# Reordering of the steps in the second half of the main loop body of the banded attention path, with a new PSUM bank assignment for the last head-group pair

A Trainium2 kernel in Tile, reviewed for correctness before it was run.

## The reference

~~~python
import numpy as np
import jax
import jax.numpy as jnp
def _softmax(x, axis=-1):
    return jax.nn.softmax(x, axis=axis)
def _gelu(x):
    return jax.nn.gelu(x, approximate=True)
def _silu(x):
    return jax.nn.silu(x)
def _sigmoid(x):
    return jax.nn.sigmoid(x)
def _layernorm(x, axis=-1, eps=1e-05):
    m = jnp.mean(x, axis=axis, keepdims=True)
    v = jnp.var(x, axis=axis, keepdims=True)
    return (x - m) / jnp.sqrt(v + eps)
def _scatter_add(tgt, idx, src, axis=0):
    return tgt.at[idx].add(src)
def _segment_sum(src, seg, n):
    return jax.ops.segment_sum(src, seg, n)
kernel_name = 'mk_sandwich_d1_jaxref_r2_320b6b'
def setup_inputs(seed: int=0):
    np.random.seed(seed)
    _w = jnp.asarray
    def _L0_attn_setup():
        import jax, jax.numpy as jnp
        import numpy as np
        D_MODEL = 512
        NUM_HEADS = 16
        HEAD_DIM = D_MODEL // NUM_HEADS
        ALPHA = 1.0
        key = jax.random.key(seed)
        ks = jax.random.split(key, 9)
        B, T, D = (2, 1024, D_MODEL)
        s = 1.0 / np.sqrt(D)
        inp = {'x': jax.random.normal(ks[0], (B, T, D), dtype=jnp.float32), 'Wq': jax.random.uniform(ks[1], (D, D), jnp.float32, -s, s), 'bq': jax.random.uniform(ks[2], (D,), jnp.float32, -s, s), 'Wk': jax.random.uniform(ks[3], (D, D), jnp.float32, -s, s), 'bk': jax.random.uniform(ks[4], (D,), jnp.float32, -s, s), 'Wv': jax.random.uniform(ks[5], (D, D), jnp.float32, -s, s), 'bv': jax.random.uniform(ks[6], (D,), jnp.float32, -s, s), 'Wo': jax.random.uniform(ks[7], (D, D), jnp.float32, -s, s), 'bo': jax.random.uniform(ks[8], (D,), jnp.float32, -s, s)}
        return inp
    _L0_attn_in = _L0_attn_setup()
    def _L0_ffn_setup():
        import jax, jax.numpy as jnp
        import numpy as np
        IN_FEATURES = 512
        ACT_BITS = 4
        def _hadamard(size: int) -> np.ndarray:
            h = np.array([[1.0]], dtype=np.float64)
            while h.shape[0] < size:
                h = np.block([[h, h], [h, -h]])
            return (h / np.sqrt(size)).astype(np.float32)
        def _quantize_activations(x, bits=ACT_BITS):
            pos = 2 ** (bits - 1) - 1
            neg = 2 ** (bits - 1)
            scale = jnp.clip(jnp.max(jnp.abs(jax.lax.stop_gradient(x)), axis=-1, keepdims=True), 1e-05) / pos
            q = jnp.clip(jnp.round(x / scale), -neg, pos) * scale
            return x + jax.lax.stop_gradient(q - x)
        def _ternary_quantize_ste(w):
            scale = jnp.clip(jnp.mean(jnp.abs(jax.lax.stop_gradient(w)), axis=1, keepdims=True), 1e-05)
            n = w / scale
            tern = jnp.where(n > 0.5, 1.0, jnp.where(n < -0.5, -1.0, 0.0))
            q = tern * scale
            return w + jax.lax.stop_gradient(q - w)
        key = jax.random.key(seed)
        k1, k2 = jax.random.split(key)
        x = jax.random.normal(k1, (8, 4096, IN_FEATURES), dtype=jnp.float32)
        bound = 1.0 / np.sqrt(IN_FEATURES)
        weight = jax.random.uniform(k2, (512, IN_FEATURES), dtype=jnp.float32, minval=-bound, maxval=bound)
        return {'x': x, 'weight': weight}
    _L0_ffn_in = _L0_ffn_setup()
    _d = {'L0_attn_x': _L0_attn_in['x'], 'L0_attn_Wq': _L0_attn_in['Wq'], 'L0_attn_bq': _L0_attn_in['bq'], 'L0_attn_Wk': _L0_attn_in['Wk'], 'L0_attn_bk': _L0_attn_in['bk'], 'L0_attn_Wv': _L0_attn_in['Wv'], 'L0_attn_bv': _L0_attn_in['bv'], 'L0_attn_Wo': _L0_attn_in['Wo'], 'L0_attn_bo': _L0_attn_in['bo'], 'L0_ffn_weight': _L0_ffn_in['weight']}
    _x0 = _d['L0_attn_x']
    _d['L0_attn_x'] = jax.random.normal(jax.random.fold_in(jax.random.key(seed), 1), (8, 1024, 512), dtype=_x0.dtype)
    del _x0
    return _d
def reference(L0_attn_x, L0_attn_Wq, L0_attn_bq, L0_attn_Wk, L0_attn_bk, L0_attn_Wv, L0_attn_bv, L0_attn_Wo, L0_attn_bo, L0_ffn_weight):
    def _L0_attn_ref(x, Wq, bq, Wk, bk, Wv, bv, Wo, bo):
        import jax, jax.numpy as jnp
        import numpy as np
        D_MODEL = 512
        NUM_HEADS = 16
        HEAD_DIM = D_MODEL // NUM_HEADS
        ALPHA = 1.0
        B, T, D = x.shape
        H, hd = (NUM_HEADS, HEAD_DIM)
        def split_heads(y):
            return y.reshape(B, T, H, hd).transpose(0, 2, 1, 3)
        Q = split_heads(x @ Wq.T + bq)
        K = split_heads(x @ Wk.T + bk)
        V = split_heads(x @ Wv.T + bv)
        scores = jnp.einsum('bhid,bhjd->bhij', Q, K) / jnp.sqrt(jnp.float32(hd))
        t = jnp.arange(T)
        delta = t[:, None] - t[None, :]
        causal_mask = delta < 0
        decay = jnp.where(causal_mask, 0.0, -delta.astype(jnp.float32) ** ALPHA)
        scores = jnp.where(causal_mask, -jnp.inf, scores) + decay
        attn = jax.nn.softmax(scores, axis=-1)
        out = jnp.einsum('bhij,bhjd->bhid', attn, V)
        out = out.transpose(0, 2, 1, 3).reshape(B, T, D)
        return out @ Wo.T + bo
    def _L0_ffn_ref(x, weight):
        import jax, jax.numpy as jnp
        import numpy as np
        IN_FEATURES = 512
        ACT_BITS = 4
        def _hadamard(size: int) -> np.ndarray:
            h = np.array([[1.0]], dtype=np.float64)
            while h.shape[0] < size:
                h = np.block([[h, h], [h, -h]])
            return (h / np.sqrt(size)).astype(np.float32)
        def _quantize_activations(x, bits=ACT_BITS):
            pos = 2 ** (bits - 1) - 1
            neg = 2 ** (bits - 1)
            scale = jnp.clip(jnp.max(jnp.abs(jax.lax.stop_gradient(x)), axis=-1, keepdims=True), 1e-05) / pos
            q = jnp.clip(jnp.round(x / scale), -neg, pos) * scale
            return x + jax.lax.stop_gradient(q - x)
        def _ternary_quantize_ste(w):
            scale = jnp.clip(jnp.mean(jnp.abs(jax.lax.stop_gradient(w)), axis=1, keepdims=True), 1e-05)
            n = w / scale
            tern = jnp.where(n > 0.5, 1.0, jnp.where(n < -0.5, -1.0, 0.0))
            q = tern * scale
            return w + jax.lax.stop_gradient(q - w)
        H = jnp.asarray(_hadamard(IN_FEATURES))
        xh = x @ H
        xq = _quantize_activations(xh)
        wq = _ternary_quantize_ste(weight)
        return jnp.einsum('bsi,oi->bso', xq, wq)
    x = L0_attn_x
    x = x + _layernorm(_L0_attn_ref(_layernorm(x, axis=-1), L0_attn_Wq, L0_attn_bq, L0_attn_Wk, L0_attn_bk, L0_attn_Wv, L0_attn_bv, L0_attn_Wo, L0_attn_bo), axis=-1)
    x = x + _layernorm(_L0_ffn_ref(_layernorm(x, axis=-1), L0_ffn_weight), axis=-1)
    return x
_drawn_inputs = setup_inputs
def setup_inputs(seed=0):
    import zlib
    import numpy as np
    out = dict(_drawn_inputs(seed))
    spreads = {}
    factors = {}
    for name, (base, spread) in spreads.items():
        noise = np.random.default_rng([zlib.crc32(name.encode()), seed]).standard_normal(out[name].shape)
        drawn = base * np.exp(spread * noise) if base else spread * noise
        out[name] = jnp.asarray(drawn.astype(out[name].dtype))
    for name, factor in factors.items():
        out[name] = (out[name] * factor).astype(out[name].dtype)
    return out
~~~

## The kernel before

This version passed the check below.

Parts that the change does not touch are left out, as marked.

~~~python
import math
from contextlib import ExitStack
import concourse.bass as bass
import concourse.tile as tile
from concourse import mybir
from concourse.masks import make_identity
from concourse._compat import with_exitstack
F32 = mybir.dt.float32
BF16 = mybir.dt.bfloat16
I32 = mybir.dt.int32
AF = mybir.ActivationFunctionType
ALU = mybir.AluOpType
AX = mybir.AxisListType
P = 128
B, T, D = 8, 1024, 512
H, HD = 16, 32
KD = D // P
CT = 512
NCHUNK = T // CT
TPC = CT // P
HPG = P // HD
NG = H // HPG
EPS = 1e-5
SCALE_MIN = 1e-5
QPOS = 7.0
MASKED = -3.0e38
ROUND = 12582912.0
ROOT_HD = math.sqrt(HD)
SLACK = 1.01
BAND_LIMIT = 12.5
NORM, REST = 4, 14
# ... lines 32 to 47 left out
):
    nc = tc.nc
    PSUM = bass.MemoryType.PSUM
    xf = x.rearrange("b t d -> (b t) d")
    of = out.rearrange("b t d -> (b t) d")
    const = ctx.enter_context(tc.tile_pool(name="const", bufs=1))
    ident = const.tile([P, P], F32, name="ident")
    make_identity(nc, ident)
    ident_bf = const.tile([P, P], BF16, name="ident_bf")
    nc.vector.tensor_copy(ident_bf, ident)
    neghalf = const.tile([P, TPC], F32, name="neghalf")
    nc.gpsimd.memset(neghalf, -0.5)
    round_col = const.tile([P, 1], F32, name="round_col")
    nc.gpsimd.memset(round_col, ROUND)
    half1 = const.tile([P, 1], F32, name="half1")
    nc.gpsimd.memset(half1, 0.5)
    ones = const.tile([P, P], F32, name="ones")
    nc.gpsimd.memset(ones, 1.0)
    decay_cols = const.tile([P, 2, 2], F32, name="decay_cols")
    for own in range(2):
        for h in range(2):
            nc.gpsimd.iota(
                decay_cols[:, own, h : h + 1],
                pattern=[[0, 1]],
                base=-(P // 4 + h * P // 2 + (0 if own else P)),
                channel_multiplier=1,
                allow_small_or_imprecise_dtypes=True,
            )
    nc.gpsimd.memset(decay_cols[P // 2 :, 1, 0:1], MASKED)
    head_rows = const.tile([P, HD], BF16, name="head_rows")
# ... lines 78 to 80 left out
    bq_sb = const.tile([P, KD], F32, name="bq_sb")
    bk_sb = const.tile([P, KD], F32, name="bk_sb")
    bvT_sb = const.tile([P, KD], F32, name="bvT_sb")
    had_sb = const.tile([P, P], F32, name="had_sb")
    had0_sb = const.tile([P, P], F32, name="had0_sb")
    bqk_step = const.tile([P, 2, 2], F32, name="bqk_step")
    bo2 = const.tile([P, D], F32, name="bo2")
    allmax = const.tile([P, 1], F32, name="allmax")
    nc.gpsimd.memset(allmax, 0.0)
    ternT = const.tile([P, KD, D], BF16, name="ternT")
    wscale_row = const.tile([P, D], F32, name="wscale_row")
    def rstd_of(small, var, n, name):
        r = small.tile([P, n], F32, tag=f"rstd{n}", name=name)
# ... lines 94 to 96 left out
    def stats(small, src, name):
        st = small.tile([P, 6], F32, tag="st", name=f"st_{name}")
        mv = small.tile([P, 2], F32, tag="mv", name=f"mv_{name}")
# ... lines 100 to 102 left out
    def norm_in(pools, row0, xnT, t, name):
        xc = pools.row.tile([P, D], F32, tag="xc", name=f"xc_{name}", bufs=2)
# ... lines 105 to 108 left out
        xn = pools.row.tile([P, D], F32, tag="w", name=f"xn_{name}", bufs=1)
        nmr = pools.small.tile([P, 1], F32, tag="nmr", name=f"nmr_{name}")
# ... lines 111 to 114 left out
        pt = pools.ps_m.tile([P, KD, P], F32, tag="pm", name=f"xnT_ps_{name}")
# ... lines 116 to 119 left out
    def project(pools, name, lhs, rhs):
        ps = pools.ps_m.tile([P, D], F32, tag="pm", name=f"{name}_ps")
# ... lines 122 to 132 left out
    def rest(pools, n, row0, oT, warm=(0, 0, 0), last=False, made=None, homes=("wT", "qi")):
        row, small = pools.row, pools.small
        yield
        xr = row.tile([P, D], F32, tag="u3" if last else "xr", name=f"xr_{n}", bufs=1)
        nc.sync.dma_start(xr, xf[row0, :])
        if not made:
            ps = project(pools, f"o_{n}", oT, lambda k: wo_sb[:, k, :])
        yield
        if made:
            y = made()
        else:
            y = row.tile([P, D], F32, tag="y", name=f"y_{n}", bufs=2)
# ... lines 145 to 147 left out
        ca = small.tile([P, 1], F32, tag="ca", name=f"ca_{n}")
        nc.gpsimd.tensor_scalar(ca, mva[:, 0:1], ra, -1.0, ALU.mult, ALU.mult)
        yield
        x1 = row.tile([P, D], F32, tag="x1", name=f"x1_{n}", bufs=3)
        nc.vector.scalar_tensor_tensor(x1, y, ra, xr, ALU.mult, ALU.add)
        half = D // 2
        u = row.tile([P, D], F32, tag=homes[0], name=f"u_{n}", bufs=1)
# ... lines 155 to 157 left out
        w = row.tile([P, 2, 2, P], F32, tag="w", name=f"w_{n}", bufs=1)
# ... lines 159 to 161 left out
        pt = pools.ps_m.tile([P, KD, P], F32, tag="pm", name=f"wT_ps_{n}")
# ... lines 163 to 166 left out
        wT = row.tile([P, KD, P], F32, tag=homes[0], name=f"wT_{n}", bufs=1)
        nc.scalar.copy(wT, pt)
        yield
        xh = pools.ps_m.tile([P, D], F32, tag="pm", name=f"h_{n}_ps")
        for _ in range(warm[1]):
            nc.tensor.matmul(xh[:, :P], ones, ones, start=True, stop=True)
        for k in range(KD):
            nc.tensor.matmul(
                xh[:, k * P : (k + 1) * P],
                wT[:, k, :],
                had_sb if k else had0_sb,
                start=True,
                stop=True,
            )
        var = small.tile([P, 1], F32, tag="var", name=f"var_{n}")
# ... lines 182 to 184 left out
        rb = small.tile([P, 1], F32, tag="rstd1", name=f"rstd_b_{n}")
# ... lines 186 to 188 left out
        sc = small.tile([P, 1], F32, tag="sc", name=f"sc_{n}")
# ... lines 190 to 192 left out
        isc = small.tile([P, 1], F32, tag="isc", name=f"isc_{n}")
# ... lines 194 to 196 left out
        qf = row.tile([P, D], F32, tag=homes[0], name=f"qf_{n}", bufs=1)
        nc.scalar.activation(qf, xh, AF.Identity, bias=round_col, scale=isc)
        qi = row.tile([P, D], BF16, tag=homes[1], name=f"qi_{n}", bufs=1)
        nc.vector.tensor_scalar(qi, qf, ROUND, QPOS, ALU.subtract, ALU.min)
        yield
        pq = pools.ps_m.tile([P, KD, P], BF16, tag="pm", name=f"qiT_ps_{n}")
# ... lines 203 to 206 left out
        qiT = row.tile([P, KD, P], BF16, tag=homes[1], name=f"qiT_{n}", bufs=1)
# ... lines 208 to 211 left out
        y2 = row.tile(
            [P, D], F32, tag="w" if last else "y2", name=f"y2_{n}", bufs=1 if last else 2
        )
        nc.vector.scalar_tensor_tensor(y2, acc, sc, wscale_row, ALU.mult, ALU.mult)
# ... lines 216 to 218 left out
        cc = small.tile([P, 1], F32, tag="cc", name=f"cc_{n}")
# ... lines 220 to 240 left out
    class Banks:
        def __init__(self, pool):
            self.pool, self.turn, self.named = pool, 0, None
        def tile(self, shape, dtype, tag, name):
            at, self.named = self.turn if self.named is None else self.named, None
            self.turn = (at + 1) % 3
            return self.pool.tile(shape, dtype, tag=f"{tag}{at}", name=name)
    def band():
        es = ExitStack()
        pools = Pools()
        pools.row = es.enter_context(tc.tile_pool(name="row", bufs=2))
        pools.small = es.enter_context(tc.tile_pool(name="small", bufs=4))
        big = es.enter_context(tc.tile_pool(name="big", bufs=2))
        wts = es.enter_context(tc.tile_pool(name="wts", bufs=1))
        pools.ps_m = Banks(es.enter_context(tc.tile_pool(name="ps_m", bufs=1, space=PSUM)))
        ps_s = es.enter_context(tc.tile_pool(name="ps_s", bufs=1, space=PSUM))
        ps_a = es.enter_context(tc.tile_pool(name="ps_a", bufs=1, space=PSUM))
# ... lines 258 to 264 left out
        def norm_tile(ch, t):
            if t == 0:
                ch.xnT = big.tile([P, KD, CT], F32, tag="xnT", name=f"xnT_{ch.n}")
            r0 = ch.b * T + ch.c * CT + t * P
            return norm_in(pools, slice(r0, r0 + P), ch.xnT, t, f"{ch.n}_{t}")
        def norms_of(ch, which, srcs):
            ps = pools.ps_m.tile([P, CT], F32, tag="pm", name=f"n{which}_{ch.n}")
# ... lines 272 to 276 left out
        def largest_of(ch, which, ps):
            m = small.tile([P, 1], F32, tag=f"m{which}", name=f"m{which}_{ch.n}")
            nc.vector.tensor_reduce(m, ps, AX.X, ALU.max)
            return m
        def squares(ch, which, src):
            sq = row.tile([P, KD, CT], BF16, tag="sq", name=f"sq{which}_{ch.n}", bufs=1)
# ... lines 283 to 285 left out
        HB = 2
        HW = HB * P
        class Weight:
# ... lines 289 to 292 left out
            def combine(self):
                made = []
                for i in (1, 2, 4):
                    made.append(wts.tile([P, HB, HW], F32, name=f"{self.name}_s{i}"))
# ... lines 297 to 305 left out
        class Projections:
            ORDER = (1, 2, 6, 7, 5, 3, 4)
            def __init__(self, ch, before):
# ... lines 309 to 311 left out
                ch.qT = big.tile([P, KD, CT], F32, tag="qT", name=f"qT_{ch.n}")
                ch.kT = big.tile([P, KD, CT], F32, tag="kT", name=f"kT_{ch.n}")
                ch.v = big.tile([P, TPC, D], F32, tag="v", name=f"v_{ch.n}")
            def combine(self, which, engine=nc.gpsimd):
# ... lines 316 to 318 left out
                if which == 0:
                    t = big.tile([P, KD, HB, HW], F32, tag="T", name=f"T_{self.ch.n}", bufs=1)
# ... lines 321 to 324 left out
                elif which == 1:
                    engine.tensor_tensor(self.t[:, 2], b22, b12, ALU.subtract)
                    self.parts[7] = self.t[:, 2]
                else:
                    engine.tensor_tensor(self.t[:, 3], self.t[:, 1], b21, ALU.subtract)
                    self.parts[4] = self.t[:, 3]
            def product(self):
# ... lines 332 to 336 left out
                ps = pools.ps_m.tile([P, HB, HW], F32, tag="pm", name=f"{name}_ps")
                for o in range(HB):
                    osl = slice(o * P, (o + 1) * P)
                    for i in range(HB):
                        a, b = (x, w) if kind == 2 else (w, x)
                        nc.tensor.matmul(
                            ps[:, o, :], a[:, i, osl], b[:, i, :], start=(i == 0), stop=(i == HB - 1)
                        )
                self.undrained.append((kind, which, ps, name))
            def drain(self):
# ... lines 347 to 355 left out
                if which == 1:
                    self.u = row.tile([P, HB, HW], F32, tag="u2", name=f"u2_{name}", bufs=1)
                    if kind == 2:
                        nc.scalar.copy(self.u, ps)
                    else:
                        for o in range(HB):
                            nc.scalar.activation(
# ... lines 363 to 371 left out
                elif which == 7:
                    self.u3 = row.tile([P, HB, HW], F32, tag="u3", name=f"u3_{name}", bufs=1)
                    if kind == 2:
                        nc.vector.tensor_tensor(self.u3, ps, self.u, ALU.add)
                    else:
                        for o in range(HB):
                            nc.vector.scalar_tensor_tensor(
# ... lines 379 to 388 left out
                elif which == 4:
                    nc.vector.tensor_tensor(c21, ps, self.u3, ALU.add)
                else:
                    nc.vector.tensor_tensor(c12, ps, self.u, ALU.add)
            def square(self):
                ch = self.ch
                self.sq = squares(ch, "k", ch.kT) if self.done >= 14 else squares(ch, "q", ch.qT)
            def bound(self):
                self.which = "q" if self.done < 14 else "k"
                self.norms = norms_of(self.ch, self.which, self.sq)
            def largest(self):
                if self.which == "q":
                    self.ch.mq = largest_of(self.ch, "q", self.norms)
                else:
                    self.ch.mk = largest_of(self.ch, "k", self.norms)
                    self.multiply()
            def multiply(self):
                ch, before = self.ch, self.before
                if ch.c:
                    mk = small.tile([P, 1], F32, tag="mkb", name=f"mkb_{ch.n}")
                    nc.vector.tensor_tensor(mk, ch.mk, before.mk, ALU.max)
                    mb = small.tile([P, 1], F32, tag="mb", name=f"mb_{ch.n}")
                    nc.vector.tensor_tensor(mb, ch.mq, before.mq, ALU.max)
                    nc.vector.tensor_tensor(mb, mb, mk, ALU.mult)
                    nc.vector.tensor_tensor(allmax, allmax, mb, ALU.max)
                else:
                    mk = ch.mk
                m2 = small.tile([P, 1], F32, tag="m2", name=f"m2_{ch.n}")
                nc.vector.tensor_tensor(m2, ch.mq, mk, ALU.mult)
                self.diag = diagonal(m2, ch.n)
            def shift(self, engine=nc.gpsimd):
                ch = self.ch
                shift = small.tile([P, 1], F32, tag="shift", name=f"shift_{ch.n}")
                nc.gpsimd.tensor_tensor(shift, spread_max(self.diag, ch.n), half1, ALU.pow)
                engine.tensor_scalar(shift, shift, -SLACK, -0.5, ALU.mult, ALU.add)
                engine.tensor_scalar(shift, shift, ROUND, None, ALU.add)
                engine.tensor_scalar(shift, shift, ROUND, None, ALU.subtract)
                ch.bias = small.tile([P, 2, 2], F32, tag="bias", name=f"bias_{ch.n}")
                engine.tensor_scalar(ch.bias, decay_cols, shift, None, ALU.add)
        class Output:
            def __init__(self, ch, half):
# ... lines 430 to 435 left out
            def combine(self, which):
                if which == 0:
                    self.t0 = row.tile([P, HB, P], F32, tag="t0", name=f"t0_{self.n}", bufs=1)
                    nc.gpsimd.tensor_tensor(self.t0, self.b12, self.b11, ALU.subtract)
                elif which == 1:
                    self.t1 = row.tile([P, HB, P], F32, tag="t1", name=f"t1_{self.n}", bufs=1)
# ... lines 442 to 445 left out
                    }
                else:
                    nc.vector.tensor_tensor(self.b21, self.t1, self.b21, ALU.subtract)
                    self.parts[4] = self.b21
            def products(self, *which):
                name = "_".join(map(str, which))
                ps = pools.ps_m.tile([P, 2, HW], F32, tag="pm", name=f"o{name}_{self.n}_ps")
# ... lines 453 to 462 left out
            def drain(self, which):
# ... lines 464 to 466 left out
                if which in (2, 5):
                    tt = which // 5
                    self.y[tt] = row.tile(
                        [P, D], F32, tag="y", name=f"y_{self.n}_{tt}", bufs=2
                    )
                if which == 1:
                    self.u = row.tile([P, HW], F32, tag="ou", name=f"ou_{self.n}", bufs=1)
# ... lines 474 to 476 left out
                elif which == 6:
                    add(self.u, ps, self.u, ALU.add)
                    self.u3 = row.tile([P, HW], F32, tag="ou3", name=f"ou3_{self.n}", bufs=1)
# ... lines 480 to 484 left out
                elif which == 5:
                    add(self.y[1][:, right], ps, self.u3, ALU.add)
                    add(self.u, ps, self.u, ALU.add)
                else:
                    add(self.y[1][:, left], ps, self.u, ALU.add)
        def diagonal(col, n):
            diag = row.tile([P, P], F32, tag="diag", name=f"diag_{n}", bufs=1)
            nc.vector.tensor_scalar(diag, ident, col, None, ALU.mult)
            return diag
        def spread_max(diag, n):
            ps = pools.ps_m.tile([P, P], F32, tag="pm", name=f"m_ps_{n}")
            nc.tensor.matmul(ps, ones, diag, start=True, stop=True)
            m = small.tile([P, 1], F32, tag="spread", name=f"spread_{n}")
            nc.vector.tensor_reduce(m, ps, AX.X, ALU.max)
            return m
        class Unit:
# ... lines 501 to 507 left out
            def keys(self, which):
                m = 2 * self.half + which
                return (self.before, TPC - 1) if m < 0 else (self.ch, m)
            PARTS = ((0, 0, 2 * P, P), (-1, 0, P, 0), (1, P, P, 3 * P))
            HALF = P // 2
            HALVES = (
                (0, 0, 0, 3), (0, 1, 1, 3), (1, 0, 2, 2), (-1, 1, 0, 2), (-1, 0, 0, 1), (1, 1, 3, 1),
            )
            def parts(self):
                return [p for p in self.PARTS if not (self.first and p[0] < 0)]
            def scores(self):
                ch, g = self.ch, self.g
# ... lines 520 to 537 left out
                pr = big.tile([P, HPG, 2, 2, P], F32, tag="pr", name=f"pr_{self.n}")
                s5 = s.rearrange("p h (r o c) -> p h r o c", r=2, o=2)
                for own in range(2):
                    r0 = 1 if self.first and not own else 0
                    for h in range(2):
                        cols = slice(h * P // 2, (h + 1) * P // 2)
# ... lines 544 to 549 left out
                self.pr = pr
            def mask(self):
                own = self.pr[:, :, :, 1, :]
                nc.gpsimd.affine_select(
# ... lines 554 to 561 left out
            def add_keys(self, engine=nc.gpsimd):
                self.both = big.tile([P, HPG, 2, P], F32, tag="both", name=f"both_{self.n}", bufs=1)
                pr, r0 = self.pr, 1 if self.first else 0
                engine.tensor_tensor(
                    self.both[:, :, r0:], pr[:, :, r0:, 0, :], pr[:, :, r0:, 1, :], ALU.add
# ... lines 567 to 569 left out
            def values(self):
                av = ps_a.tile([P, 2, 2 * P], F32, tag="av", name=f"av_{self.n}")
                pr = self.pr.rearrange("p h r o c -> p h (r o c)")
                parts = self.parts()
                for at_part, (which, qc, w, sc) in enumerate(parts):
                    kc, at = self.keys(which)
                    for hh in range(HPG):
# ... lines 577 to 584 left out
                        )
                of = [None] if self.both else (1, 0)
                for at_part, own in enumerate(of):
                    for hh in range(HPG):
                        nc.tensor.matmul(
# ... lines 590 to 592 left out
                            if own is None
                            else self.pr[:, hh, :, own],
                            start=(at_part == 0),
                            stop=(at_part == len(of) - 1),
# ... lines 597 to 599 left out
            def divide(self):
                av = self.av
                nblk = 2 * P // HD
                st = row.tile([P, nblk, HD], F32, tag="st", name=f"sumT_{self.n}", bufs=1)
                nc.vector.transpose(st.rearrange("p b c -> p (b c)"), av[:, 1, :])
                rc = small.tile([P, nblk], F32, tag="rc", name=f"rc_{self.n}")
                nc.vector.reciprocal(rc, st[:, :, 0])
                rn = row.tile([P, nblk, HD], F32, tag="st", name=f"rn_{self.n}", bufs=1)
# ... lines 608 to 611 left out
        s = ps_s.tile([P, HPG, 4 * P], F32, name="s")
# ... lines 613 to 615 left out
        WARM = {1: (24, 2, 6), 2: (0, 2, 6), 3: (8, 2, 4), 4: (8, 2, 0), 5: (8, 2, 0)}
        LEFT = TPC + 2
        def start_rest(ch, t):
# ... lines 619 to 622 left out
            return rest(
# ... lines 624 to 628 left out
                left == 1,
                None if left <= LEFT else lambda: ch.made[half].y[tt],
                {1: ("u2", "t0"), 2: ("sq", "t1")}.get(left, ("wT", "qi")),
            )
        def bank(at):
            pools.ps_m.named = at
        x0 = big.tile([P, TPC, D], F32, tag="pr", name="x0")
# ... lines 636 to 643 left out
        warm = ps_a.tile([P, 2, 2 * P], F32, tag="av", name="warm")
# ... lines 645 to 647 left out
        ch.xnT = big.tile([P, KD, CT], F32, tag="xnT", name=f"xnT_{ch.n}")
# ... lines 649 to 653 left out
        def normalised(t):
            mv, r = made[t]
            xn = row.tile([P, D], F32, tag="x1", name=f"xn_{ch.n}_{t}", bufs=3)
            nc.vector.tensor_scalar(xn, x0[:, t, :], mv[:, 0:1], r, ALU.subtract, ALU.mult)
            made[t] = xn
        def transposed(t):
            pt = pools.ps_m.tile([P, KD, P], F32, tag="pm", name=f"xnT_ps_{ch.n}_{t}")
# ... lines 661 to 677 left out
        for t in range(TPC):
# ... lines 679 to 685 left out
            if t == 0:
                transposed(1)
                normalised(3)
                transposed(2)
                weights[1].combine()
            elif t == 1:
                transposed(3)
# ... lines 693 to 696 left out
            elif t == 2:
                go(0)
                for kind in range(3):
                    first.combine(kind, nc.vector)
            else:
                weights[0].combine()
                weights[0].replace()
                next(prep)
        kinds = len(Projections.ORDER)
        first.done = kinds
        for i in range(kinds):
            first.product()
            first.drain()
            if i in (0, 2, 4):
                go((1, 2, 3)[i // 2])
            elif i in (1, 3):
                go((2, 3)[i // 2])
            next(prep)
        sqk = squares(ch, "k", ch.kT)
        first.done = 0
        sqq = row.tile([P, KD, CT], BF16, tag="sq", name=f"sqq_{ch.n}", bufs=1)
        for i in range(kinds):
            first.product()
            first.drain()
            if i == 1:
                ch.mk = largest_of(ch, "k", norms_of(ch, "k", sqk))
            elif i == 4:
                squares_of(sqq, slice(0, HB), slice(0, HW))
            elif i == 5:
                squares_of(sqq, slice(0, KD), slice(HW, CT))
            if i == 0:
                next(prep)
        squares_of(sqq, slice(HB, KD), slice(0, HW))
        weights[2].combine()
        weights[2].replace()
        bank(1)
        next(prep)
        bank(2)
        next(prep)
        bank(1)
        ch.mq = largest_of(ch, "q", norms_of(ch, "q", [sqq[:, o, :] for o in range(KD)]))
        first.multiply()
        bank(0)
        next(prep)
        bank(2)
        go(3)
        bank(1)
        first.shift(nc.vector)
        next(prep)
        def steps(gen, count):
            for _ in range(count):
                if gen is not None:
                    next(gen)
        def ahead(gens):
            held = None
            for g in gens:
                next(g)
                if held:
                    yield held
                held = g
            yield held
            while True:
                yield None
        norms_due = ahead(norm_tile(ch, t) for ch in chunks[2:] for t in range(TPC))
        rests_due = ahead(start_rest(ch, t) for ch in chunks for t in range(TPC))
        held, one, two = 0, 1, 2
        unit = None
        rest_a = rest_b = None
        for at, ch in enumerate(chunks[:-1]):
            before = chunks[at - 1] if ch.c else None
            nxt = chunks[at + 1]
            proj = Projections(nxt, ch if nxt.c else None)
            ch.oT = [
                big.tile([P, NG, 2 * P], F32, tag="oT", name=f"oT_{ch.n}_{half}")
                for half in range(2)
            ]
            for u in range(0, 2 * NG, 2):
                pair = u % NG == 0
                out = chunks[at - 1 if u == 0 else at].made[1 if u == 0 else 0] if pair else None
                if at == u == 0:
                    norm = next(norms_due)
                    steps(norm, 1)
                new = Unit(ch, before, u)
                new.scores()
                if at == u == 0:
                    proj.combine(0, nc.vector)
                if unit:
                    unit.values()
                    unit.divide()
                if out:
                    out.combine(1)
                unit = new
                steps(rest_a, 1)
                unit.mask()
                unit.add_keys()
                bank(one)
                proj.product()
                proj.drain()
                if u >= 4:
                    proj.square()
                if at or u:
                    norm = next(norms_due)
                    steps(norm, 1)
                bank(two)
                proj.product()
                proj.drain()
                rest_b = rest_a
                bank(held)
                steps(rest_b, 1)
                steps(norm, 1)
                if u == 0:
                    if at:
                        proj.combine(0)
                    proj.combine(1)
                rest_a = next(rests_due) if at or u >= 4 else None
                bank(one)
                if out:
                    out.products(1, 2)
                    steps(rest_a, 1)
                    out.drain(1)
                    out.drain(2)
                    bank(held)
                    steps(rest_b, 1)
                    out.combine(2)
                    steps(rest_b, 1)
                    bank(two)
                    out.products(6, 7)
                    out.drain(6)
                    out.drain(7)
                    bank(one)
                    out.products(4, 5)
                    out.drain(4)
                    steps(rest_a, 1)
                    out.drain(5)
                    bank(held)
                    steps(norm, 1)
                    bank(two)
                    out.products(3)
                    out.drain(3)
                else:
                    if not pair:
                        proj.product()
                        steps(rest_a, 2)
                        proj.drain()
                    bank(two)
                    steps(rest_b, 1)
                new = Unit(ch, before, u + 1)
                new.scores()
                if u >= 4:
                    bank(held)
                    proj.bound()
                late = at == 0 and u < NG
                if not late:
                    unit.values()
                if u >= 4:
                    held, one, two = one, two, held
                bank(held)
                proj.product()
                if late:
                    unit.values()
                if not out:
                    steps(rest_b, 1)
                if u >= 4:
                    proj.largest()
                new.mask()
                if not out:
                    bank(one)
                    steps(norm, 1)
                steps(rest_a, 1)
                proj.drain()
                steps(rest_b, 1)
                new.add_keys()
                if u < 6:
                    unit.divide()
                if pair:
                    bank(one)
                    proj.product()
                    proj.drain()
                if u == 6:
                    bank(two)
                    proj.shift()
                    unit.divide()
                unit = new
                bank(two)
                steps(rest_a, 1)
                if u == 6:
                    bank(one)
                    proj.product()
                    proj.drain()
                bank(held)
                proj.product()
                proj.drain()
                bank(two)
                held, two = two, held
                steps(rest_a, 1)
                steps(rest_b, 1)
                steps(rest_a, 2)
                if u == 0:
                    proj.combine(2)
                if not pair and (at, u) < (len(chunks) - 2, 6):
                    Output(ch, u // NG).combine(0)
                if at == 0 and u == 0:
                    wo.combine()
                elif at == 0 and u == 2:
                    wo.replace()
                    nc.gpsimd.tensor_tensor(bo2[:, HW:], bo2[:, HW:], bo2[:, :HW], ALU.subtract)
                elif at == len(chunks) - 2 and u == 4:
                    nc.sync.dma_start(wo_sb, woT.rearrange("(k p) d -> p k d", p=P))
                    nc.gpsimd.tensor_tensor(bo2[:, HW:], bo2[:, HW:], bo2[:, :HW], ALU.add)
        ch, before = chunks[-1], chunks[-2]
        ch.oT = [
            big.tile([P, NG, 2 * P], F32, tag="oT", name=f"oT_{ch.n}_{half}") for half in range(2)
        ]
        new = Unit(ch, before, 0)
        new.scores()
        unit.values()
        unit.divide()
        unit = new
        steps(rest_a, 1)
        new = Unit(ch, before, 1)
        new.scores()
        unit.mask()
        rest_b, rest_a = rest_a, next(rests_due)
        bank(held)
        steps(rest_b, 1)
        bank(one)
        steps(rest_a, 1)
        bank(two)
        steps(rest_b, 1)
        steps(rest_a, 1)
        unit.values()
        steps(rest_b, 1)
        new.mask()
        unit.divide()
        unit = new
        for u in range(2, 2 * NG, 2):
            late, rest_b, rest_a = rest_b, rest_a, next(rests_due)
            steps(rest_b, 1)
            new = Unit(ch, before, u)
            new.scores()
            unit.values()
            unit.divide()
            unit = new
            unit.mask()
            bank(held)
            steps(rest_b, 1)
            bank(one)
            steps(rest_b, 2)
            steps(late, 1)
            steps(rest_b, 1)
            new = Unit(ch, before, u + 1)
            new.scores()
            bank(two)
            steps(rest_a, 1)
            steps(rest_b, 1)
            new.mask()
            steps(late, 1)
            bank(held)
            steps(rest_b, 1)
            unit.values()
            steps(rest_a, 1)
            unit.divide()
            unit = new
            bank(one)
            steps(rest_b, 2)
            if u == 2:
                diag = diagonal(allmax, "all")
            elif u == 4:
                bank(held)
                okm = spread_max(diag, "all")
                nc.vector.tensor_scalar(ok, okm, (BAND_LIMIT / SLACK) ** 2, None, ALU.is_le)
            one, two = two, one
        late, rest_b, rest_a = rest_b, rest_a, next(rests_due)
        rest_c = next(rests_due)
        tails = {"l": late, "b": rest_b, "a": rest_a, "c": rest_c}
        steps(rest_b, 1)
        unit.values()
        unit.divide()
        order = "b0 b1 b l b a2 b l b0 a b1 c0 b a c a2 a1 b c a a c0 a c2 c c a0 a1 b c a c0 a c2 c c a c"
        for step in order.split():
            if step[1:]:
                bank((held, one, two)[int(step[1:])])
            next(tails[step[0]])
        es.close()
    def general():
        es = ExitStack()
        pools = Pools()
        pools.row = es.enter_context(tc.tile_pool(name="g_row", bufs=2))
        pools.small = es.enter_context(tc.tile_pool(name="g_small", bufs=4))
        big = es.enter_context(tc.tile_pool(name="g_big", bufs=2))
        pools.ps_m = es.enter_context(tc.tile_pool(name="g_ps_m", bufs=3, space=PSUM))
        ps_s = es.enter_context(tc.tile_pool(name="g_ps_s", bufs=2, space=PSUM))
        ps_a = es.enter_context(tc.tile_pool(name="g_ps_a", bufs=1, space=PSUM))
        small, row = pools.small, pools.row
        gw = es.enter_context(tc.tile_pool(name="g_w", bufs=1))
        wq_sb, wk_sb, wv_sb = (
            load_weight(w, n, nc.sync, gw) for w, n in ((wqT, "g_wq"), (wkT, "g_wk"), (wvT, "g_wv"))
        )
        prepare_q(wq_sb, False)
        decay = big.tile([P, T], F32, name="decay", bufs=1)
        nc.gpsimd.iota(
            decay,
            pattern=[[1, T]],
            base=P - T,
            channel_multiplier=-1,
            allow_small_or_imprecise_dtypes=True,
        )
        nc.gpsimd.affine_select(
            out=decay,
            in_=decay,
            compare_op=ALU.is_ge,
            fill=MASKED,
            base=T - P,
            pattern=[[-1, T]],
            channel_multiplier=1,
        )
        def attention(ib, qT, kTs, vs):
            nb = ib + 1
            width = nb * P
            qsl = slice((ib % TPC) * P, (ib % TPC + 1) * P)
            sums = small.tile([P, H], F32, tag="sums", name=f"g_sums_{ib}")
            av = ps_a.tile([P, NG, P], F32, tag="av", name=f"g_av_{ib}")
            for g in range(NG):
                prs = []
                mx = small.tile([P, HPG], F32, tag="mx", name=f"g_mx_{ib}_{g}")
                for hh in range(HPG):
                    hsl = slice(hh * HD, (hh + 1) * HD)
                    s = ps_s.tile([P, T], F32, tag="s", name=f"g_s_{ib}_{g}_{hh}")
                    for c in range(ib // TPC + 1):
                        w = min(CT, width - c * CT)
                        nc.tensor.matmul(
                            s[:, c * CT : c * CT + w],
                            qT[hsl, g, qsl],
                            kTs[c][hsl, g, :w],
                            start=True,
                            stop=True,
                        )
                    pr = row.tile([P, T], F32, tag="pr", name=f"g_pr_{ib}_{g}_{hh}", bufs=5)
                    prs.append(pr)
                    nc.vector.tensor_tensor_reduce(
# ... lines 1037 to 1055 left out
                for jb in range(nb):
                    pt = pools.ps_m.tile([P, HPG, P], F32, tag="pm", name=f"g_pT_ps_{ib}_{g}_{jb}")
                    for hh in range(HPG):
                        nc.tensor.transpose(pt[:, hh, :], prs[hh][:, jb * P : (jb + 1) * P], ident)
                    prT = row.tile([P, HPG, P], F32, tag="prT", name=f"g_prT_{ib}_{g}_{jb}", bufs=3)
# ... lines 1061 to 1071 left out
            rsw = row.tile([P, H, HD], F32, tag="rsw", name=f"g_rsw_{ib}", bufs=1)
            nc.vector.tensor_copy(rsw, sums.unsqueeze(2).to_broadcast([P, H, HD]))
            rp = pools.ps_m.tile([P, NG, P], F32, tag="pm", name=f"g_rp_{ib}")
# ... lines 1075 to 1082 left out
            rn = row.tile([P, NG, P], F32, tag="rn", name=f"g_rn_{ib}", bufs=1)
            nc.scalar.copy(rn, rp)
            oT = row.tile([P, NG, P], F32, tag="oT", name=f"g_oT_{ib}", bufs=2)
            nc.vector.tensor_tensor(oT, av, rn, ALU.mult)
            return oT
        with tc.For_i(0, B, 1) as b:
            kTs, vs = [], []
            for c in range(NCHUNK):
                n = f"g_{c}"
                xnT = big.tile([P, KD, CT], F32, tag="xnT", name=f"xnT_{n}", bufs=1)
# ... lines 1093 to 1096 left out
                qT = big.tile([P, KD, CT], F32, tag="qT", name=f"qT_{n}", bufs=1)
                kT = big.tile([P, KD, CT], F32, tag="kT", name=f"kT_{n}")
                v = big.tile([P, TPC, D], F32, tag="v", name=f"v_{n}")
# ... lines 1100 to 1114 left out
    def load_weight(w, name, dma, pool, tag=None, whole=True):
        s = pool.tile([P, KD, D], F32, name=name, **({"tag": tag} if tag else {}))
# ... lines 1117 to 1122 left out
    wo_sb = const.tile([P, KD, D], F32, name="wo_sb")
# ... lines 1124 to 1140 left out
    def prepare(pools, wf_sb):
        row, w = pools.row, wf_sb
        ws = const.tile([P, KD], F32, name="wscale")
        below = row.tile([P, D], F32, tag="y", name="absolute", bufs=2)
# ... lines 1145 to 1147 left out
        hi = const.tile([P, KD], F32, name="wscale_hi")
        lo = const.tile([P, KD], F32, name="wscale_lo")
        nc.vector.tensor_scalar(hi, ws, 0.5, None, ALU.mult)
        nc.vector.tensor_scalar(lo, ws, -0.5, None, ALU.mult)
        diag = row.tile([P, KD, P], F32, tag="xr", name="wdiag", bufs=1)
        belows, terns = {}, {}
        yield
        def less(k):
            below = row.tile([P, D], F32, tag="y", name=f"below_{k}", bufs=2)
            nc.vector.tensor_scalar(below, w[:, k, :], lo[:, k : k + 1], None, ALU.is_lt)
            belows[k] = below
        def ternary(k):
            tern = row.tile([P, D], BF16, tag=("qi", "st")[k % 2], name=f"tern_{k}", bufs=1)
# ... lines 1161 to 1167 left out
        def transposed(k):
            pt = pools.ps_m.tile([P, KD, P], BF16, tag="pm", name=f"ternT_ps_{k}")
# ... lines 1170 to 1187 left out
        bvw = row.tile([P, D], F32, tag="wT", name="bvw", bufs=1)
        nc.gpsimd.tensor_scalar(bvw, wo_sb[:, 0, :], bvT_sb[:, 0:1], None, ALU.mult)
        for k in range(1, KD):
            more = row.tile([P, D], F32, tag="y2", name=f"bvw_{k}", bufs=2)
# ... lines 1192 to 1198 left out
        pr = pools.ps_m.tile([P, D], F32, tag="pm", name="wscale_ps")
# ... lines 1200 to 1202 left out
        ps = pools.ps_m.tile([P, D], F32, tag="pm", name="bo2_ps")
# ... lines 1204 to 1206 left out
        pt = pools.ps_m.tile([P, 2, KD, P], BF16, tag="pm", name="ternT_ps_2")
# ... lines 1208 to 1216 left out
    ok = const.tile([P, 1], I32, name="ok")
# ... lines 1218 to 1228 left out
def kernel(**inputs):
# ... lines 1230 to 1248 left out
    for name, a in given.items():
        a = np.ascontiguousarray(a)
        arrays[f"in_{name}"] = a
        args.append(
            nc.dram_tensor(f"in_{name}", a.shape, mybir.dt.from_np(a.dtype), kind="ExternalInput").ap()
        )
    args.append(nc.dram_tensor("out_0", (B, T, D), F32, kind="ExternalOutput").ap())
# ... lines 1256 to 1260 left out
~~~

## The change

The main loop interleaves one chunk's attention with the next chunk's Strassen-style projections, the input norms of a later chunk and the two running output tails `rest_a` and `rest_b`. This version issues the norm's transposes before the next projection product. It starts `rest_a`'s residual step earlier than `rest_b`'s final drain, and issues `proj.combine(2)` sooner. On the last pair (`u == 6`) it moves the score-bound broadcast `proj.shift()` between a product and its drain, and takes the three `ps_m` banks in a new order that keeps the Hadamard result in `held` without a swap.

~~~diff
--- before.py
+++ after.py
@@ -849,21 +849,23 @@
                 if not late:
                     unit.values()
                 if u >= 4:
                     held, one, two = one, two, held
+                if not out:
+                    bank(one)
+                    steps(norm, 1)
                 bank(held)
                 proj.product()
                 if late:
                     unit.values()
+                if u == 6:
+                    proj.largest()
+                new.mask()
+                steps(rest_a, 1)
+                if u == 4:
+                    proj.largest()
                 if not out:
                     steps(rest_b, 1)
-                if u >= 4:
-                    proj.largest()
-                new.mask()
-                if not out:
-                    bank(one)
-                    steps(norm, 1)
-                steps(rest_a, 1)
                 proj.drain()
                 steps(rest_b, 1)
                 new.add_keys()
                 if u < 6:
@@ -872,28 +874,33 @@
                     bank(one)
                     proj.product()
                     proj.drain()
                 if u == 6:
-                    bank(two)
-                    proj.shift()
                     unit.divide()
                 unit = new
                 bank(two)
                 steps(rest_a, 1)
                 if u == 6:
                     bank(one)
                     proj.product()
+                    bank(held)
+                    proj.shift()
                     proj.drain()
-                bank(held)
-                proj.product()
-                proj.drain()
-                bank(two)
-                held, two = two, held
+                    bank(two)
+                    proj.product()
+                    proj.drain()
+                    bank(held)
+                else:
+                    bank(held)
+                    proj.product()
+                    proj.drain()
+                    bank(two)
+                    held, two = two, held
                 steps(rest_a, 1)
+                if u == 0:
+                    proj.combine(2)
                 steps(rest_b, 1)
                 steps(rest_a, 2)
-                if u == 0:
-                    proj.combine(2)
                 if not pair and (at, u) < (len(chunks) - 2, 6):
                     Output(ch, u // NG).combine(0)
                 if at == 0 and u == 0:
                     wo.combine()
~~~

## The check

The check is the build for the chip, then a run in the instruction-level simulator with its race detector on. The run must end, and the outputs must be finite and agree with the reference within bounds. The ways it can end:

A. it passes
B. a data race: two accesses to the same memory (SBUF, PSUM or DRAM) that nothing orders, a PSUM bank conflict among them
C. a semaphore race: a wait that different increments can meet, or an increment or clear that is not ordered with a wait and can change what the wait sees
D. deadlock or hang: instructions wait on each other for ever, whether the build finds the cycle, the simulator stops, or the run times out
E. NaN or inf turns up in an output or on the way
F. wrong values: finite, but they differ from the reference by more than the check allows
G. a read of memory that was never written or still holds another tile's data, or an access out of bounds
H. the build refuses the kernel: no space, an operand or instruction that the hardware rules do not allow, or a check of the builder such as low-precision accumulation
I. the chip stops the program with an error

## The review, before the run

Tile derives every semaphore here, and the change adds no tile, shape, dtype or arithmetic. The real risk is order: three single-buffer PSUM tags `pm0..pm2` picked by `bank()`, several `bufs=1` SBUF tags, and generators whose steps must meet the right bank.

**Generator step counts.** `REST` is 14 and `NORM` is 4. After the change each body still advances `rest_a` seven times, then once more before `unit.mask()`. As `rest_b` it advances five times, and `ahead` supplies one. That gives 14. Norm gets three steps plus one ahead. No generator is overrun. From the tail's `order` string, PSUM is taken in rest steps 2 (only without `made`), 5, 6, 10 and 11, and by norm's step 4.

**Products.** The counts are 5+5+5+6 = 21 for `u` = 0, 2, 4, 6. At most one is undrained at a time, including `proj.product()`, `proj.shift()`, `proj.drain()`. `largest` reads `self.which`, set by `bound`, so moving it does not change q or k.

**Banks, u = 0 and 2.** Norm's step 4 goes to `one`, whose product is already drained, at `u == 2` and in the first body's `u == 0`; in later bodies `out` is set at `u == 0` too and it runs in the `out` branch. The product goes to `held`, where `pq` was copied out in step 10. At `u == 2`, `acc` sits in `two` until `rest_b` step 12, and the next user of `two` is `rest_a` step 5, later in the code. Safe.

**Banks, u = 4.** `out` is set, so norm step 4 and `rest_b` step 12 ran in the `out` branch. `norms` is in the old `held`, which becomes `two`. `largest` reads it before `rest_a` step 5 takes that bank. Safe.

**Banks, u = 6.** Call held, one, two at entry H, O, W. After rotation they are O, W, H.
- H: `pq`, norms, `rest_a`'s `pt`, last product. Each is read before the next is written.
- O: products 16, 18, 19, then the `spread_max` tile, then `xh`. Product 19 is drained before `shift`.
- W: product 17, `acc` from step 11, norm's `pt`, product 20.

`xh` ends in O, and `held` is still O. The next chunk's `bank(held)` for step 10, and the code after the loop, therefore find it where they expect. The missing swap is deliberate and consistent.

**Least trusted place.** This is W at `u == 6`. `bank(one)` and `steps(norm, 1)` now come before the `steps(rest_b, 1)` that reads `acc` through `scalar_tensor_tensor(y2, acc, sc, wscale_row, ...)`. The norm's transposes must wait for a read later in the code.

The chain extends further. Norm's `xn` and the rest's `w` share tag `"w"` with `bufs=1`. So `rest_a`'s `w` waits for the transposes, which wait for `acc` to be released by `y2`.

That is a cycle only if `y2` needs `w` or the norm. It needs `acc`, `sc` from step 8, `wscale_row`, and a `y2` slot (`bufs=2`, with the older user finished in the previous body). All of these are earlier work. A release waits for all accessors, and ready work may pass blocked work, so `y2` runs, W frees and the norm proceeds. Only a strictly in-order Vector queue with `w` ahead of `y2` would lock.

**SBUF tags.**
- Norm still reads `xn` before `rest_a` writes `w`.
- In the main loop `x1` has three slots and at most two live users.
- `wT` is free after `qf` in step 9.
- `T` for `combine(2)` is first needed by part 4, which is the seventh product, at `u == 2`.
- `diag` is written in `multiply` and read in `shift`, before any later `diagonal`.
- `xnT` of a chunk two ahead reuses a slot whose projections finished an iteration earlier.

**Uninitialised reads and numerics.** `ch.bias` is still written at `u == 6`, before the next chunk's first `scores()`. When `norm` or a rest is `None`, the pending bank name is overridden by the next `bank()` before any tile call. Accumulation groups stay whole in their own banks, and no value is computed differently.

Chances: A 86%, B 1%, C 0.5%, D 7%, E 0.5%, F 2%, G 1%, H 1.5%, I 0.5%.
Forecast: A.

## The result

The version deadlocked.

~~~text
DeadlockException: Deadlock detected!
Tile xnT_ps_1_0_3_1277 (needed by I-1278, InstMatmult from kernel.py::117) is waiting for a slot of tag 'pm1' of pool 'ps_m' (bufs=1); all of that tag's slots are held by f_0_0_0_ps_1221.
Tile w_0_0_1_1306 (needed by I-1307, InstTensorTensor from kernel.py::159) is waiting for a slot of tag 'w' of pool 'row' (bufs=1); all of that tag's slots are held by xn_1_0_3_1186.
If the tiles on a line above must be live at the same time, raise bufs= for their tag or give some of them another tag.
  line 1263, in kernel: with tile.TileContext(nc) as tc:
~~~

## The repair

A later version passed the same check. Against the failing version:

~~~diff
--- before.py
+++ after.py
@@ -842,29 +842,29 @@
                     steps(rest_b, 1)
                 new = Unit(ch, before, u + 1)
                 new.scores()
                 if u >= 4:
                     bank(held)
                     proj.bound()
                 late = at == 0 and u < NG
                 if not late:
                     unit.values()
-                if u >= 4:
+                if u == 4:
                     held, one, two = one, two, held
                 if not out:
                     bank(one)
                     steps(norm, 1)
+                if u == 6:
+                    proj.largest()
                 bank(held)
                 proj.product()
                 if late:
                     unit.values()
-                if u == 6:
-                    proj.largest()
                 new.mask()
                 steps(rest_a, 1)
                 if u == 4:
                     proj.largest()
                 if not out:
                     steps(rest_b, 1)
                 proj.drain()
                 steps(rest_b, 1)
                 new.add_keys()
~~~

## Which parts matter

Each of these was run through the same check:

- only the part of the repair at lines 851 to 851 (from `if u >= 4:`) of the failing version: passed the check
- only the part of the repair at lines 856 to 856 (from `bank(held)`) of the failing version: deadlocked, as before

## Why

**The trip.** `norms_due` starts at chunk `1_0`. One norm is taken per value of `u`, so `xn_1_0_3` belongs to `at == 0`, `u == 6`. `rests_due` is first drawn at `u == 4`, so at `u == 6` `rest_b` is `0_0_0` and `rest_a` is `0_0_1`. All four tile names in the message fit this trip.

**The banks.** `held, one, two` start as 0, 1, 2.
- After `u == 0` they are 2, 1, 0, and after `u == 2` they are 0, 1, 2.
- At `u == 4` the rotation and the final swap leave 0, 2, 1.
- At `u == 6`, `bank(two)` with `steps(rest_b, 1)` puts `f_0_0_0_ps` in `pm1`.
- Then `held, one, two = one, two, held` gives 2, 1, 0. The moved `bank(one)` with `steps(norm, 1)` therefore asks for `pm1`.

**Code order.**
1. An earlier norm step writes `xn_1_0_3` (tag `w`, one slot).
2. `rest_b` fills `f_0_0_0_ps` in `pm1`.
3. The norm transposes into `xnT_ps_1_0_3`, also `pm1`.
4. `steps(rest_a, 1)` writes `w_0_0_1`, tag `w`.
5. `steps(rest_b, 1)` reads `f` through `scalar_tensor_tensor(y2, acc, sc, wscale_row, ...)`.

**Who waits.** The transposes (3) wait for the older `f` (2), whose last reader is `y2` (5). `w_0_0_1` (4) waits for the older `xn_1_0_3` (1), whose last readers are the transposes (3). The build ends stuck if `y2` cannot go before `w_0_0_1`, and the message shows that `f` was never released. Before the change, `y2` came ahead of both the transposes and the `w` write, so this loop could not form.

**What is not settled.** The message does not say what keeps `y2` back. It lists no slot wait for `y2`, and the shown operands of `y2` are all written earlier. The likeliest remaining link is its place behind `w_0_0_1`. If line 159 is also on Vector and that stream keeps code order, the cycle closes. That line is left out, so this link is inferred.

**The repair.** `if u >= 4:` becoming `if u == 4:` removes the fault, and this part alone passed. Without rotation at `u == 6`, `bank(one)` is `pm2`. Its last product is already drained by `proj.drain()` in the `if not pair:` branch. The transposes can run, `xn_1_0_3` is released, `w_0_0_1` gets its slot and `y2` follows. This is a cure, because the wait itself is gone.

The second part puts `proj.largest()` ahead of the product. Alone it deadlocked as before, so by itself it does not remove the fault. It fits the new banks: without rotation the product takes `pm0`, where the norms of `proj.bound()` lie, and the move puts their reader first. It was not needed to pass. With the rotation part alone, the product waits in `pm0` for a `largest` that stands later in the code, and that run passed. A reader placed after the waiter is thus not fatal by itself. In the failing trip a second slot wait stands between waiter and reader.

Moving the norm step alone back behind `rest_b`'s step would not be enough if the inferred link is right, because `w_0_0_1` would still stand ahead of `y2` and still wait for the transposes. Putting `rest_b`'s step back ahead of `rest_a`'s step, so that `y2` no longer stands behind `w_0_0_1`, should break the cycle (not run).

## On a chip

The build stops on the deadlock, so no program reaches a chip. If the same waits were issued, the engines would most likely hang: the Trainium skill's "Debugging Trainium Hangs" names an unsatisfiable set of semaphore waits as a cause of kernel hangs. No run above shows this.

## The review in hindsight

The review found the place and the chain. It named bank W at `u == 6`, the transposes waiting for `acc`, `w` waiting for the transposes, and the condition: "Only a strictly in-order Vector queue with `w` ahead of `y2` would lock." It still forecast A and gave D 7%.

The step that went wrong is "ready work may pass blocked work, so `y2` runs, W frees and the norm proceeds." That work may be reordered was taken as a promise that this instruction would be. No line closed the point, and the engine of the `w` write is left out, so the condition for a lock stayed open.

The diff already showed the danger. Both slot waits come before the one read that ends them, while in the passing version `y2` came before both. Two single-slot waits ahead of their only release, with escape resting on reordering alone, deserved far more than 7%. The bank table agrees with the message, and neither the message nor the repair contradicts the step counts and the checks of `u == 2` and `u == 4`.

## What to carry to other kernels

When steps of interleaved generators are moved, list for every single-slot tag the last reader of the old tile and the first writer of the new one, and see which comes first in the code. Where the writer comes first, look for another slot wait between it and that reader: here such a pair deadlocked, while one writer placed ahead of its bank's reader passed. Work out rotating bank names as numbers for each trip, since a rotation alone decided whether the moved step asked for a free bank. Do not count on reordering to rescue a read that stands behind a blocked write.
